# A change to a kernel

A Trainium2 kernel in raw Bass. Each change is traced through the code before it is run; then its result is given, and at the end why.

## The inputs

The reference program's inputs, by name, type and shape:

~~~text
x: float32 [8, 512, 256]
ctx_1024: float32 [8, 1024, 256]
g_xattn: float32 [1]
g_ffn: float32 [1]
L0_xattn_Wq: float32 [256, 512]
L0_xattn_Wk: float32 [256, 512]
L0_xattn_Wv: float32 [256, 512]
L0_xattn_Wo: float32 [512, 256]
L0_xattn_bo: float32 [256]
L0_ffn_router_weight: float32 [8, 256]
L0_ffn_ff_pre_act_weight: float32 [8, 1024, 256]
L0_ffn_gate_weight: float32 [8, 1024, 256]
L0_ffn_ff_post_act_weight: float32 [8, 256, 1024]
~~~

## The kernel

This version passes the check below. Parts that the changes do not touch are left out, as marked.

~~~python
from contextlib import ExitStack
import concourse.bass as bass
from concourse import mybir
from concourse.bass import ds
F32 = mybir.dt.float32
F32R = mybir.dt.float32r
BF16 = mybir.dt.bfloat16
I32 = mybir.dt.int32
U32 = mybir.dt.uint32
ALU = mybir.AluOpType
ACT = mybir.ActivationFunctionType
AX = mybir.AxisListType
P = 128
B, N, D = 8, 512, 256
M = 1024
H, DH = 8, 64
INNER = H * DH
T = B * N
KC = D // P
QT = N // P
KT = M // P
UNITS = H * QT
PAIRS = H // 2
SCALE = DH ** -0.5
LN_EPS = 1e-5
E = 8
GROUPS = P // E
GT = T // GROUPS
FF = 1024
FC = FF // P
EPS = 1.1920929e-07
CAPACITY = (T * 2 * 5 + 4 * E - 1) // (4 * E)
WEIGHT_BITS = 30
CHUNK = 256
ST = CHUNK // P
LEAST_CHUNKS = 3
MOST_CHUNKS = 2 * T // CHUNK + LEAST_CHUNKS * E
PAD = LEAST_CHUNKS * CHUNK
PIECE = 512
PIECES = 3 * KC * FF // PIECE
PER_WEIGHT = PIECES // 3
BEHIND = 3
ROWS = T + PAD
RW = D + 4
JOBS = {
# ... lines 46 to 70 left out
LN_STEPS = 6
GATE_STEPS = 27
RANK_STEPS = 5
CONSTS = 16
NEXT_FROM = 22
SLOT_OF = {job: u for u, jobs in JOBS.items() for job in jobs}
END_STEPS = 29
class Body:
    def __init__(self, b, prev, own, nxt, offset, before):
        self.b, self.prev, self.own, self.nxt, self.before = b, prev, own, nxt, before
# ... lines 81 to 99 left out
    def results(self, u):
        if u > 0:
            return self.steps[u - 1]
        return [(job, c - RING) for job, c in self.before.steps[-1]] if self.before else []
    def of(self, b):
        return Body(b, self.prev, self.own, self.nxt, self.offset, self.before)
    def place(self, job):
        if SLOT_OF[job] < NEXT_FROM:
            return self.where[job]
        return self.before.where[job] - RING
RING = Body(1, True, True, True, 0, None).end
START = Body(-1, False, False, True, RING, None)
FIRST = Body(0, False, True, True, START.end - RING, START)
MIDDLE = Body(1, True, True, True, FIRST.end - RING, None)
MIDDLE.before = MIDDLE
LAST = Body(B - 1, True, True, False, MIDDLE.end - RING, MIDDLE)
END = Body(B, True, False, False, LAST.end - RING, LAST)
assert RING % 2 == 0 and MIDDLE.end - RING == FIRST.end - RING
def at(b, per_batch, n):
    return b * per_batch + n
def until(eng, sem, value):
    if not isinstance(value, int) or value > 0:
        eng.wait_ge(sem, value)
def build(nc, x, ctx_t, g_attn, g_ffn, wq, wk, wv, wo, bo, rw_t, w1_t, wg_t, w2_t, out):
    lists = nc.dram_tensor("lists", (E * ROWS, RW), F32, kind="Internal").ap()
    weights_of = nc.dram_tensor("weights_of", (E * ROWS, 1), F32, kind="Internal").ap()
    with ExitStack() as ctx:
        def sem(name):
            return ctx.enter_context(nc.semaphore(name))
        def tile(where, name, shape, dt=F32):
            return where.enter_context(nc.sbuf_tensor(name, shape, dt))
        ident = tile(ctx, "ident", [P, P])
        tanh_g = tile(ctx, "tanh_g", [P, 2])
        assigned = tile(ctx, "assigned", [P, E, T // P])
        list_end = tile(ctx, "list_end", [P, E])
        expert_row = tile(ctx, "expert_row", [P, E])
        same_expert = tile(ctx, "same_expert", [P, P])
        before_it = tile(ctx, "before_it", [P, P])
# ... lines 138 to 156 left out
        x_sum = tile(attn, "x_sum", [P, QT, D])
        rows = tile(attn, "rows", [P, QT, RW])
        bias_o = tile(attn, "bias_o", [P, D])
        rw = tile(attn, "rw", [P, KC, E])
# ... lines 161 to 188 left out
        attn.close()
        moe = ExitStack()
        w_raw = [tile(moe, f"{n}_raw", [P, KC * FF]) for n in ("w1", "wg", "w2")]
        w_parts = [[[tile(moe, f"{n}_{part}{i}", [P, KC * FF], F32R) for n in ("w1", "wg", "w2")]
                    for part in "hl"] for i in range(2)]
        w_h, w_l = [parts[0] for parts in w_parts], [parts[1] for parts in w_parts]
        e_rows = tile(moe, "e_rows", [P, ST, RW])
        et_h = tile(moe, "et_h", [P, KC, CHUNK], F32R)
        et_l = tile(moe, "et_l", [P, KC, CHUNK], F32R)
        silu = tile(moe, "silu", [P, CHUNK])
        act_f = tile(moe, "act_f", [P, 2, CHUNK])
        act_h = tile(moe, "act_h", [P, FC, CHUNK], F32R)
        act_l = tile(moe, "act_l", [P, FC, CHUNK], F32R)
        y = tile(moe, "y", [P, ST, D])
        pad_rows = tile(moe, "pad_rows", [P, ST, RW])
        zeros = tile(moe, "zeros", [P, PAD // P, D])
        y_weight = tile(moe, "y_weight", [P, ST])
        next_token = tile(moe, "next_token", [P, ST])
        y_token = tile(moe, "y_token", [P, ST], U32)
        y_at = tile(moe, "y_at", [P, ST], U32)
        e_base = tile(moe, "e_base", [P, 1])
        by_expert = tile(moe, "by_expert", [P, GT])
        work = tile(moe, "work", [P, 5, GT])
        threshold = tile(moe, "threshold", [P, 1], I32)
        candidate = tile(moe, "candidate", [P, 1], I32)
        raised = tile(moe, "raised", [P, 1], I32)
        bit = tile(moe, "bit", [P, 1], I32)
        bit_f = tile(moe, "bit_f", [P, 1])
        counts = tile(moe, "counts", [P, 4])
        table_f = tile(moe, "table_f", [P, 3, E])
        table = tile(moe, "table", [P, 4, E], I32)
        moe.close()
        banks = ExitStack()
        scores = banks.enter_context(nc.psum_tensor("scores", [P, 2, M], F32))
        turned = banks.enter_context(nc.psum_tensor("turned", [P, KT, P], F32))
        ring = banks.enter_context(nc.psum_tensor("ring", [P, 2, 512], F32))
        banks.close()
        banks = ExitStack()
        ffn1 = banks.enter_context(nc.psum_tensor("ffn1", [P, 4, 2, CHUNK], F32))
        e_turned = banks.enter_context(nc.psum_tensor("e_turned", [P, KC, CHUNK], F32))
        ffn2 = banks.enter_context(nc.psum_tensor("ffn2", [P, ST, 512], F32))
        misc = banks.enter_context(nc.psum_tensor("misc", [P, 512], F32))
# ... lines 231 to 270 left out
        gathered = sem("gathered")
        search_seq = sem("search_seq")
        search_bits = sem("search_bits")
        counted = sem("counted")
        summed = sem("summed")
        masked = sem("masked")
        ranked = sem("ranked")
        kept = sem("kept")
        wsum_done = sem("wsum_done")
        table_done = sem("table_done")
        fw_done = sem("fw_done")
        fw_stored = sem("fw_stored")
        pads_ready = sem("pads_ready")
        pads_stored = sem("pads_stored")
        first_pads = sem("first_pads")
        w_loaded = [sem(f"w_loaded{i}") for i in range(3)]
        w_first_hi = sem("w_first_hi")
        w_hi = sem("w_hi")
        w_split = sem("w_split")
        rows_loaded = sem("rows_loaded")
        e_turned_done = sem("e_turned_done")
        et_hi = sem("et_hi")
        et_lo = sem("et_lo")
        ffn1_done = sem("ffn1_done")
        silu_done = sem("silu_done")
        act_done = sem("act_done")
# ... lines 297 to 305 left out
        added = sem("added")
        def alone(eng):
            eng.sem_inc(waited, 1)
        def wait_filled(eng, body, c):
            eng.wait_ge(filled, at(body.b, RING, c + 1))
        def wait_drained(eng, body, c):
            until(eng, drained[c % 2], at(body.b, RING // 2, c // 2 + 1))
        def wait_all_drained(eng, body, places):
            for bank in range(2):
                of_bank = [c for c in places if c % 2 == bank]
                if of_bank:
                    wait_drained(eng, body, max(of_bank))
        def batches(eng, run):
            run(START)
            run(FIRST)
            for b in range(1, B - 1):
                run(MIDDLE.of(b))
            run(LAST)
            run(END)
        def wait_hi(eng, kind, b, n):
            eng.wait_ge(hi_done[kind], at(b, hi_events[kind], n + 1))
        def of_batch(body, job, u):
            kind, i, j = job
            b = body.b
            if kind == "o":
                return (b - 1 if u < 5 else b), i
            if u >= NEXT_FROM:
                b = b + 1
            return b, {"q": i, "k": 2 * i + j, "v": 4 * i + j, "x": i}[kind]
        def load_w(eng, i, e):
            w = (w1_t, wg_t, w2_t)[i]
            k = w.shape[0] // E
            eng.dma_start(w_raw[i][:, :].rearrange("p (c n) -> p c n", c=k // P),
                          w[ds(e * k, k), :].rearrange("(c p) n -> p c n", p=P))\
                .then_inc(w_loaded[i], 16)
        def pad_lists(eng, half):
            eng.wait_ge(table_done, 1)
            with eng.Fori(half * E // 2, (half + 1) * E // 2) as e:
                n = eng.value_load(table[0:1, 2, ds(e, 1)], min_val=0, max_val=T)
                row = eng.snap(n + e * ROWS)
                eng.dma_start(lists[ds(row, CHUNK), :].rearrange("(q p) c -> p q c", p=P),
                              pad_rows[:, :, :]).then_inc(pads_stored, 16)
        block = ctx.enter_context(nc.Block())
        @block.sync
        def _(sp):
            def load_x(b, dst, s):
                sp.dma_start(dst[:, :, :], x[ds(b * N, N), :].rearrange("(q p) d -> p q d", p=P))\
                    .then_inc(s, 16)
            def load_ctx(b, half):
                src = ctx_t[ds(b * D, D), half * (M // 2):(half + 1) * (M // 2)]
                sp.dma_start(ctx_raw[:, :, :], src.rearrange("(c p) m -> p c m", p=P))\
                    .then_inc(ctx_loaded, 16)
            def store_sum(b):
                sp.dma_start(out[ds(b * N, N), :].rearrange("(q p) d -> p q d", p=P), x_sum[:, :, :])\
                    .then_inc(sum_stored, 16)
            def start():
                load_x(0, x_in, x_loaded)
                load_ctx(0, 0)
                for i, (w, dst) in enumerate(((wq, probs[:, 0, :]), (wk, probs[:, 1, :]),
                                              (wv, x_sum[:, :, :].rearrange("p q d -> p (q d)")))):
                    sp.dma_start(dst.rearrange("p (c n) -> p c n", c=KC),
                                 w.rearrange("(c p) n -> p c n", p=P)).then_inc(raw_loaded[i], 16)
                sp.dma_start(tanh_g[:, 0:1], g_attn.partition_broadcast(P)).then_inc(small_loaded, 16)
                sp.dma_start(tanh_g[:, 1:2], g_ffn.partition_broadcast(P)).then_inc(small_loaded, 16)
                sp.dma_start(bias_o[:, :], bo.partition_broadcast(P)).then_inc(small_loaded, 16)
                sp.dma_start(rw[:, :, :], rw_t.rearrange("(c p) e -> p c e", p=P))\
                    .then_inc(small_loaded, 16)
                sp.wait_ge(ctx_split, 1)
                load_ctx(0, 1)
                sp.wait_ge(consts, CONSTS)
                for e in range(E):
                    sp.dma_start(lists[e * ROWS + CHUNK:e * ROWS + PAD, :]
                                 .rearrange("(q p) c -> p q c", p=P), rows[:, 0:(LEAST_CHUNKS - 1) * ST, :])\
                        .then_inc(first_pads, 16)
            def load_wo():
                for half in range(2):
                    sp.wait_ge(weights_split, 3 + half)
                    for copy_ in range(2):
                        sp.dma_start(x_sum[copy_ * DH:(copy_ + 1) * DH, :, :],
                                     wo[half * (INNER // 2):(half + 1) * (INNER // 2), :]
                                     .rearrange("(h p) d -> p h d", p=DH))\
                            .then_inc(raw_loaded[3 + half], 16)
                sp.wait_ge(weights_split, 5)
            def run(body):
                b = body.b
                if body is START:
                    start()
                    return
                if body.nxt:
                    wait_filled(sp, body, body.place(("v", 0, 0)))
                    alone(sp)
                    load_x(b + 1, x_in, x_loaded)
                if body.prev:
                    wait_drained(sp, body, body.where[("w", 1, 3)])
                    alone(sp)
                    store_sum(b - 1)
                if body.prev:
                    sp.wait_ge(sum_stored, at(b, 16, 0))
                    alone(sp)
                    sp.wait_ge(normed[1], at(b, QT, 0))
                    alone(sp)
                else:
                    load_wo()
                if body.own:
                    load_x(b, x_sum, sum_loaded)
                if body.nxt:
                    sp.wait_ge(ctx_split, at(b, 2, 2))
                    alone(sp)
                    if body.prev:
                        wait_filled(sp, body, body.where[("l", 0, 0)])
                        alone(sp)
                    load_ctx(b + 1, 0)
                    sp.wait_ge(ctx_split, at(b, 2, 3))
                    alone(sp)
                    load_ctx(b + 1, 1)
                elif body.own:
                    wait_filled(sp, body, max(body.where[job] for job in
                                              (("q", 3, 0), ("k", 3, 1), ("v", 1, 3))))
                    alone(sp)
                    for i in range(3):
                        load_w(sp, i, 0)
            batches(sp, run)
            sp.wait_ge(pads_ready, 3)
            sp.wait_ge(w_split, PIECES)
            for i in range(3):
                load_w(sp, i, 1)
            pad_lists(sp, 0)
            sp.wait_ge(pads_stored, 16 * E)
            def load_rows(row):
                sp.dma_start(e_rows[:, :, :],
                             lists[ds(row, CHUNK), :].rearrange("(q p) c -> p q c", p=P))\
                    .then_inc(rows_loaded, 16)
            sp.wait_ge(listed, 16 * 2 * QT * B)
            def expert(e, reload):
                chunks = sp.value_load(table[0:1, 0, ds(e, 1)], min_val=LEAST_CHUNKS, max_val=T // CHUNK)
                before = sp.value_load(table[0:1, 1, ds(e, 1)], min_val=0, max_val=MOST_CHUNKS)
                with sp.Fori(0, chunks) as j:
                    free = sp.snap(before + j + 1)
                    row = sp.snap(e * ROWS + j * CHUNK)
                    sp.wait_ge(e_turned_done, free)
                    sp.wait_ge(token_seen, free)
                    alone(sp)
                    load_rows(row)
                if reload:
                    for i in range(3):
                        sp.wait_ge(w_split, at(e, PIECES, PIECES + PER_WEIGHT * (i + 1)))
                        alone(sp)
                        load_w(sp, i, e + 2)
            with sp.Fori(0, E - 2) as e:
                expert(e, True)
            with sp.Fori(E - 2, E) as e:
                expert(e, False)
            total = sp.value_load(table[0:1, 3, 0:1], min_val=LEAST_CHUNKS, max_val=MOST_CHUNKS)
            free = sp.snap(total + 1)
            all_added = sp.snap(total * (16 * ST) + 16 * ST)
            sp.wait_ge(e_turned_done, free)
            sp.wait_ge(token_seen, free)
            alone(sp)
            load_rows(0)
            sp.wait_ge(rows_loaded, 16)
            sp.wait_ge(added, all_added)
            alone(sp)
        @block.gpsimd
        def _(pool):
            def const(ins):
                ins.then_inc(consts, 1)
# ... lines 472 to 476 left out
            const(nc.gpsimd.memset(same_group[:, :], 0.0))
            const(nc.gpsimd.memset(rows[:, :, :], 0.0))
            const(nc.gpsimd.iota(rev[:, :], [[-1, E]], base=E, channel_multiplier=0,
                                 allow_small_or_imprecise_dtypes=True))
            const(nc.gpsimd.iota(token[:, :], [[P, QT]], base=0, channel_multiplier=1,
                                 allow_small_or_imprecise_dtypes=True))
            const(nc.gpsimd.iota(expert_row[:, :], [[ROWS, E]], base=0, channel_multiplier=0,
                                 allow_small_or_imprecise_dtypes=True))
            const(nc.gpsimd.iota(list_end[:, :], [[ROWS, E]], base=0, channel_multiplier=0,
                                 allow_small_or_imprecise_dtypes=True))
            pool.wait_ge(consts, 7)
            const(nc.gpsimd.iota(rows[:, :, D:D + 1], [[P, QT], [0, 1]], base=T + CHUNK,
                                 channel_multiplier=1, allow_small_or_imprecise_dtypes=True))
            const(nc.gpsimd.affine_select(out=ident[:, :], in_=ident[:, :], compare_op=ALU.is_equal,
                                          fill=0.0, base=0, pattern=[[-1, P]], channel_multiplier=1))
            const(nc.gpsimd.affine_select(out=earlier[:, :], in_=earlier[:, :],
                                          compare_op=ALU.is_gt, fill=0.0, base=0, pattern=[[1, P]],
                                          channel_multiplier=-1))
            grid = same_expert[:, :].rearrange("p (e c) -> p e c", e=E)
            const(nc.gpsimd.affine_select(out=grid, in_=grid, compare_op=ALU.is_ge, fill=0.0, base=0,
                                          pattern=[[-GROUPS, E], [0, GROUPS]], channel_multiplier=1))
            pool.wait_ge(consts, 15)
            const(nc.gpsimd.affine_select(out=grid, in_=grid, compare_op=ALU.is_ge, fill=0.0,
                                          base=GROUPS - 1, pattern=[[GROUPS, E], [0, GROUPS]],
                                          channel_multiplier=-1))
            def more_consts():
                nc.gpsimd.affine_select(out=before_it[:, :], in_=same_expert[:, :],
                                        compare_op=ALU.is_gt, fill=0.0, base=0, pattern=[[1, P]],
                                        channel_multiplier=-1).then_inc(more_done, 1)
                group = same_group[:, :].rearrange("p (e c) -> p e c", e=E)
                for k in range(E):
                    pool.wait_ge(more_done, 1 + k)
                    nc.gpsimd.affine_select(out=group, in_=group, compare_op=ALU.not_equal, fill=1.0,
                                            base=-GROUPS * k, pattern=[[0, E], [-1, GROUPS]],
                                            channel_multiplier=1).then_inc(more_done, 1)
            def split_ctx(b, half):
                part = slice(half * (M // 2), (half + 1) * (M // 2))
                pool.wait_ge(ctx_loaded, at(b, 32, 16 * (half + 1)))
                alone(pool)
                nc.gpsimd.tensor_scalar(ctx_h[:, :, part], ctx_raw[:, :, :], 1.0, 1.0,
                                        ALU.mult, ALU.mult).then_inc(ctx_hi, 1)
                pool.wait_ge(ctx_hi, at(b, 2, half + 1))
                nc.gpsimd.tensor_tensor(ctx_l[:, :, part], ctx_raw[:, :, :],
                                        ctx_h[:, :, part].bitcast(F32), ALU.subtract)\
                    .then_inc(ctx_split, 1)
            def make_pads():
                nc.gpsimd.memset(zeros[:, :, :], 0.0).then_inc(pads_ready, 1)
                nc.gpsimd.memset(pad_rows[:, :, :], 0.0).then_inc(pads_ready, 1)
                pool.wait_ge(pads_ready, 2)
                nc.gpsimd.iota(pad_rows[:, :, D:D + 1], [[P, ST], [0, 1]], base=T,
                               channel_multiplier=1, allow_small_or_imprecise_dtypes=True)\
                    .then_inc(pads_ready, 1)
            def power(which, b):
                pool.wait_ge(var_done[which], at(b, 1, 1))
                nc.gpsimd.tensor_tensor(norm[:, which, 1, :], norm[:, which, 0, :], minus_half[:, :],
                                        ALU.pow).then_inc(pow_done[which], 1)
            def normalise(which, b, src, dst):
                pool.wait_ge(ln_ready[which], at(b, 1, 1))
                alone(pool)
                for q in range(QT):
                    nc.gpsimd.tensor_scalar(dst[:, q, 0:D], src[:, q, :],
                                            norm[:, which, 4, q:q + 1], norm[:, which, 5, q:q + 1],
                                            ALU.mult, ALU.add).then_inc(normed[which], 1)
            def scatter(b, i):
                q, k = i // 2, i % 2
                if i == 0:
                    pool.wait_ge(list_row_done, at(b, 1, 1))
                    alone(pool)
                nc.gpsimd.indirect_dma_start(
                    lists[:, :], bass.IndirectOffsetOnAxis(ap=list_row[:, k, q:q + 1], axis=0),
                    rows[:, q, :], None).then_inc(listed, 16)
            def run(body):
                b = body.b
                for u in range(len(body.steps)):
                    if u % 2 == 0 and (body.own if u > 0 else body.prev):
                        pool.wait_ge(rec_done, at(b, UNITS // 2, u // 2))
                        alone(pool)
                        for n in (u - 2, u - 1):
                            k = n % 4
                            nc.gpsimd.tensor_scalar(probs[:, k, :], probs[:, k, :],
                                                    row_rec[:, k:k + 1], 1.0,
                                                    ALU.mult, ALU.mult).then_inc(scaled, 1)
                    if body is FIRST and u == 3:
                        more_consts()
                    if body is END and u == 13:
                        make_pads()
                    if body.prev:
                        if u == 8:
                            power(1, b - 1)
                        if u == 11:
                            pool.wait_ge(first_pads, 16 * E)
                            normalise(1, b - 1, x_sum, rows)
                        if body.own and u in (29, 30):
                            for k in range(QT):
                                scatter(b - 1, QT * (u - 29) + k)
                        if u == UNITS - 1:
                            pool.wait_ge(listed, at(b - 1, 16 * 2 * QT, 16 * 2 * QT))
                            alone(pool)
                    if body.own and u == 14:
                        pool.wait_ge(sum_loaded, at(b, 16, 16))
                        pool.wait_ge(bias_done, 1)
                        nc.gpsimd.tensor_tensor(
                            x_sum[:, :, :], x_sum[:, :, :],
                            bias_o[:, :].unsqueeze(1).to_broadcast([P, QT, D]), ALU.add)\
                            .then_inc(biased, 1)
                    if body.nxt:
# ... lines 583 to 587 left out
                            if body.own:
                                wait_filled(pool, body, max(body.where[job] for job in
                                                            (("k", 3, 1), ("v", 1, 3))))
                            split_ctx(b + 1, 0)
                        if u == 24:
                            split_ctx(b + 1, 1)
                if body is END:
                    for i in range(2 * QT):
                        scatter(b - 1, i)
            batches(pool, run)
            pool.wait_ge(listed, 16 * 2 * QT * B)
            pool.wait_ge(sum_stored, 16 * B)
            pool.wait_ge(pads_ready, 3)
            nc.gpsimd.dma_start(out[T:ROWS, :].rearrange("(q p) d -> p q d", p=P), zeros[:, :, :])\
                .then_inc(added, 16)
            nc.gpsimd.dma_start(weights_of.rearrange("(e t) o -> e (t o)", e=E)[:, T:ROWS],
                                zeros[0:E, 0:PAD // D, :].rearrange("p q d -> p (q d)"))\
                .then_inc(added, 16)
            pool.wait_ge(added, 16 * ST)
            pool.wait_ge(fw_stored, 16 * E)
            pool.wait_ge(pads_stored, 16 * E)
            def gather(g):
                pool.wait_ge(token_done, g + 1)
                alone(pool)
                for st in range(ST):
                    nc.gpsimd.indirect_dma_start(
                        y_weight[:, st:st + 1], None, weights_of[:, :],
                        bass.IndirectOffsetOnAxis(ap=y_at[:, st:st + 1], axis=0))\
                        .then_inc(weight_here, 16)
            def scatter_add(g):
                pool.wait_ge(added, g * (16 * ST) + 16 * ST)
                for st in range(ST):
                    pool.wait_ge(y_done[st], g + 2)
                    alone(pool)
                    nc.gpsimd.indirect_dma_start(
                        out[:, :], bass.IndirectOffsetOnAxis(ap=y_token[:, st:st + 1], axis=0),
                        y[:, st, :], None, compute_op=ALU.add).then_inc(added, 16)
            pool.wait_ge(table_done, 1)
            with pool.Fori(0, E) as e:
                chunks = pool.value_load(table[0:1, 0, ds(e, 1)], min_val=LEAST_CHUNKS,
                                         max_val=T // CHUNK)
                before = pool.value_load(table[0:1, 1, ds(e, 1)], min_val=0,
                                         max_val=MOST_CHUNKS)
                with pool.Fori(0, chunks) as j:
                    g = pool.snap(before + j)
                    gather(g)
                    scatter_add(g)
        def passes(out_, st, mv, start, stop):
            (sh, sl), (mh, ml) = st, mv
            nc.tensor.matmul(out_, sh, mh, start=start, stop=False)
            nc.tensor.matmul(out_, sh, ml, start=False, stop=False)
            return nc.tensor.matmul(out_, sl, mh, start=False, stop=stop)
        @block.tensor
        def _(pe):
# ... lines 642 to 644 left out
            def make_scores(body, u):
                b, pair, q = body.b, u // (2 * QT), u // 2 % QT
                buf, toks = pair % 2, slice(q * P, (q + 1) * P)
                if q == 0:
                    wait_all_drained(pe, body, [body.place(("q", pair, 0))] +
                                     [body.place(("k", pair, keys)) for keys in range(2)])
                until(pe, exp_done, at(b, UNITS, u))
                for n, (st, mv) in enumerate(((q_h, k_h), (q_h, k_l), (q_l, k_h))):
                    for half in range(2):
                        cols = slice(half * 512, (half + 1) * 512)
                        for ab in range(2):
                            head = slice(ab * DH, (ab + 1) * DH)
                            last = nc.tensor.matmul(scores[:, ab, cols], st[head, buf, toks],
                                                    mv[head, buf, cols], start=n == 0, stop=n == 2)
                            if n == 2 and half == 1:
                                last.then_inc(scores_done, 1)
            def turn(body, n):
                pe.wait_ge(scaled, at(body.b, UNITS, n + 1))
                for j in range(2):
                    until(pe, pt_lo, at(body.b, 2 * UNITS, 2 * n - 1 + j))
                    for kt in range(4 * j, 4 * j + 4):
                        last = nc.tensor.transpose(turned[:, kt, :],
                                                   probs[:, n % 4, kt * P:(kt + 1) * P], ident[:, :])
                    last.then_inc(turned_done, 1)
            def wait_for_job(body, u, what):
# ... lines 670 to 677 left out
                if kind == "w":
                    if body is FIRST and j == 0:
                        pe.wait_ge(weights_split, 5)
                    o = ("o", H * i + H // 2 + 1 + j // 2 * 2, 0)
# ... lines 682 to 684 left out
                if what in (("v", 0, 0), ("k", 0, 1)):
                    pe.wait_ge(ctx_split, at(b + 1, 2, 1 + j))
                    if body is START and kind == "v":
                        pe.wait_ge(weights_split, 3)
                if kind == "q" and i == 0:
                    reads = [body.where[("x", 0, 0)], body.where[("x", 1, 0)]]
                    if body is START:
                        pe.wait_ge(weights_split, 1)
                if kind == "h":
# ... lines 694 to 761 left out
            def run(body):
                for u, jobs in enumerate(body.steps):
                    if body.own and u % 2 == 0:
                        make_scores(body, u)
                    if body.prev if u < 2 else body.own:
                        turn(body, u - 2)
                    for what, c in jobs:
                        reads = wait_for_job(body, u, what)
                        wait_all_drained(pe, body, reads + [c - 2])
                        do_job(what, ring[:, c % 2, :])
# ... lines 772 to 779 left out
            pe.wait_ge(more_done, E + 1)
            pe.wait_ge(table_done, 1)
            turns = pe.value_load(table[0:1, 3, 1:2], min_val=1, max_val=WEIGHT_BITS)
            with pe.Fori(0, turns) as i:
                pe.wait_ge(counted, i + 1)
                nc.tensor.matmul(misc[:, 0:1], same_expert[:, :], counts[:, 0:1],
                                 start=True, stop=True).then_inc(summed, 1)
            pe.wait_ge(masked, 1)
            nc.tensor.matmul(misc[:, 0:1], same_expert[:, :], counts[:, 1:2], start=True, stop=True)
# ... lines 789 to 791 left out
            nc.tensor.matmul(misc[:, GT:2 * GT], same_group[:, :], work[:, 3, :],
                             start=True, stop=True).then_inc(wsum_done, 1)
            def turn_rows(loaded):
                pe.wait_ge(rows_loaded, loaded)
                for kc in range(KC):
                    for st in range(ST):
                        last = nc.tensor.transpose(e_turned[:, kc, st * P:(st + 1) * P],
                                                   e_rows[:, st, kc * P:(kc + 1) * P], ident[:, :])
                last.then_inc(e_turned_done, 1)
            def up(g, c, parity):
                pe.wait_ge(act_done, g * FC + c + 1)
                for i in range(2):
                    for kc in range(KC):
                        cols = slice(kc * FF + c * P, kc * FF + (c + 1) * P)
                        last = passes(ffn1[:, c % 4, i, :],
                                      (w_h[parity][i][:, cols], w_l[parity][i][:, cols]),
                                      (et_h[:, kc, :], et_l[:, kc, :]), kc == 0, kc == KC - 1)
                last.then_inc(ffn1_done, 1)
            def down(g, c, parity):
                pe.wait_ge(act_lo, g * FC + c + 1)
                for st in range(ST):
                    if c == 0:
                        pe.wait_ge(y_done[st], g + 1)
                    toks, cols = slice(st * P, (st + 1) * P), slice(c * D, (c + 1) * D)
                    last = passes(ffn2[:, st, 0:D], (act_h[:, c, toks], act_l[:, c, toks]),
                                  (w_h[parity][2][:, cols], w_l[parity][2][:, cols]),
                                  c == 0, c == FC - 1)
                    if c == FC - 1:
                        last.then_inc(ffn2_done, 1)
            def chunk(g, parity, follows):
                pe.wait_ge(et_lo, g + 1)
                for c in range(FC):
                    up(g, c, parity)
                    if c == 0 and follows:
                        down(g - 1, FC - 1, parity)
                    if c == FC - 2:
                        turn_rows(g * 16 + 32)
                    if c >= BEHIND:
                        down(g, c - BEHIND, parity)
                for c in range(FC - BEHIND, FC - 1):
                    down(g, c, parity)
            turn_rows(16)
            with pe.Fori(0, E // 2) as pair:
                for parity in range(2):
# ... lines 836 to 840 left out
                    with pe.Fori(1, chunks) as j:
                        chunk(pe.snap(before + j), parity, True)
                    down(pe.snap(before + chunks - 1), FC - 1, parity)
        @block.scalar
        def _(act):
            act.sem_inc(y_done[0], 1)
            def hi(dst, src):
                return nc.scalar.activation(dst, src, ACT.Copy)
            def split_raw(i, raw, dst, loads):
                act.wait_ge(raw_loaded[i], 16 * loads)
                hi(dst, raw).then_inc(raw_hi, 1)
# ... lines 852 to 876 left out
            def high_turned(b, n):
                toks = slice((n // 2 % 2) * P, (n // 2 % 2 + 1) * P)
                for j in range(2):
                    act.wait_ge(turned_done, at(b, 2 * UNITS, 2 * n + j + 1))
                    keys = slice(4 * j, 4 * j + 4)
                    hi(pt_h[:, n % 2, keys, toks], turned[:, keys, :]).then_inc(pt_hi, 1)
            def exponent(b, n):
                k = n % 4
                act.wait_ge(neg_done, at(b, UNITS, n + 1))
                nc.scalar.activation(probs[:, k, :], scores[:, n % 2, :], ACT.Exp,
                                     bias=neg_max[:, k:k + 1], accum_out=row_sum[:, k:k + 1])\
                    .then_inc(exp_done, 1)
            def run(body):
                b = body.b
                for u in range(len(body.steps)):
# ... lines 892 to 903 left out
                    if body.prev and u == 21:
                        wait_drained(act, body, body.where[("l", 0, 0)])
                        nc.scalar.activation(gate[:, 1, :, :], gate[:, 0, :, :], ACT.Exp)\
                            .then_inc(gate_exp, 1)
                    if body is END and u == 8:
                        wait_filled(act, body, body.where[("w", 1, 3)])
                        for i in range(3):
                            act.wait_ge(w_loaded[i], 16)
                            hi(w_h[0][i][:, :], w_raw[i][:, :]).then_inc(w_first_hi, 1)
                    if body is START and u in (19, 23):
                        flat = x_sum[:, :, :].rearrange("p q d -> p (q d)")
                        parts = (wq_h, probs[:, 0, :]), (wk_h, probs[:, 1, :]), (wv_h, flat)
                        for i in ((0,) if u == 19 else (1, 2)):
                            dst, raw = parts[i]
                            split_raw(i, raw, dst[:, :, :].rearrange("p c n -> p (c n)"), 1)
                    if body is FIRST and u in (5, 9):
                        half = (u - 5) // 4
                        part = slice(half * 4, half * 4 + 4)
                        act.wait_ge(raw_loaded[3 + half], 16 * 2)
                        hi(wo_x[DH:P, part, :], x_sum[DH:P, :, :])
                        hi(wo_h[:, part, :], x_sum[:, :, :]).then_inc(raw_hi, 1)
            act.wait_ge(small_loaded, 64)
            nc.scalar.activation(tanh_g[:, :], tanh_g[:, :], ACT.Tanh).then_inc(tanh_done, 1)
            batches(act, run)
            act.wait_ge(pads_ready, 3)
            pad_lists(act, 1)
            act.wait_ge(fw_done, 1)
            for e in range(E):
                act.dma_start(weights_of[e * ROWS:e * ROWS + T, :]
                              .rearrange("(c k) o -> c (k o)", k=GT),
                              by_expert[e * GROUPS:(e + 1) * GROUPS, :]).then_inc(fw_stored, 16)
            def finish(n):
                act.wait_ge(weight_here, n * (16 * ST))
                act.wait_ge(ffn2_done, n * ST)
                act.wait_ge(added, n * (16 * ST))
                nc.scalar.activation(y[:, 0, :], ffn2[:, 0, 0:D], ACT.Copy,
                                     scale=y_weight[:, 0:1]).then_inc(y_done[0], 1)
            def high_piece(e, parity, p):
                i, cols = p // PER_WEIGHT, slice(p % PER_WEIGHT * PIECE, (p % PER_WEIGHT + 1) * PIECE)
                if p % PER_WEIGHT == 0:
                    act.wait_ge(w_loaded[i], at(e, 16, 32))
                    alone(act)
                hi(w_h[1 - parity][i][:, cols], w_raw[i][:, cols]).then_inc(w_hi, 1)
            def chunk(g, follows, e=None, parity=None, pieces=()):
# ... lines 948 to 961 left out
            hi(et_h[:, :, :], e_turned[:, :, :]).then_inc(et_hi, 1)
            act.wait_ge(table_done, 1)
            def expert(e, parity, first, second):
                chunks = act.value_load(table[0:1, 0, ds(e, 1)], min_val=LEAST_CHUNKS,
                                        max_val=T // CHUNK)
                before = act.value_load(table[0:1, 1, ds(e, 1)], min_val=0, max_val=MOST_CHUNKS)
                chunk(act.snap(before + 0), False, e, parity, first)
                chunk(act.snap(before + 1), True, e, parity, second)
                with act.Fori(2, chunks) as j:
                    chunk(act.snap(before + j), True)
                finish(act.snap(before + chunks))
            first, second = range(PIECES // 2), range(PIECES // 2, PIECES)
            with act.Fori(0, E // 2 - 1) as pair:
                for parity in range(2):
                    expert(2 * pair + parity, parity, first, second)
# ... lines 977 to 979 left out
        def _(v):
# ... lines 981 to 983 left out
            def lo(dst, src, hi_part):
                return nc.vector.tensor_tensor(dst, src, hi_part.bitcast(F32), ALU.subtract)
            def split_raw(i, raw, dst, hi_part):
                v.wait_ge(raw_hi, i + 1)
                lo(dst, raw, hi_part).then_inc(weights_split, 1)
            def layer(which, b, src, part):
                var, y0, w0, w1, scale, shift = (norm[:, which, k, :] for k in range(6))
                def after(n):
                    v.wait_ge(ln_seq[which], at(b, LN_STEPS, n))
# ... lines 993 to 996 left out
                if part == 2:
                    after(2)
                    alone(v)
                    for q in range(QT):
                        last = nc.vector.bn_aggr(mean_var[:, which, q, :], stats[:, which, q, :])
# ... lines 1002 to 1022 left out
                def step(ins):
                    ins.then_inc(gate_seq, 1)
                def wide(t):
                    return t.unsqueeze(2).to_broadcast([P, QT, E])
                def twice(t):
                    return t.unsqueeze(1).to_broadcast([P, 2, QT])
# ... lines 1029 to 1089 left out
            def place_rows(body, c):
                b = body.b - 1
                def after(n):
                    v.wait_ge(rank_seq, at(b, RANK_STEPS, n))
                bank = ring[:, c % 2, :]
                wait_filled(v, body, c)
                nc.vector.tensor_tensor(gate[:, 7, :, :],
                                        bank[:, 0:QT * E].rearrange("p (q e) -> p q e", e=E),
                                        list_end[:, :].unsqueeze(1).to_broadcast([P, QT, E]),
                                        ALU.add).then_inc(rank_seq, 1)
                nc.vector.tensor_copy(rows[:, :, D], token[:, :]).then_inc(rank_seq, 1)
                after(2)
                nc.vector.tensor_tensor(list_end[:, :], list_end[:, :],
# ... lines 1103 to 1161 left out
            def highest(b, n):
                k = n % 4
                v.wait_ge(scores_done, at(b, UNITS, n + 1))
                nc.vector.tensor_reduce(
                    neg_max[:, k:k + 1], scores[:, n % 2, :].rearrange("p (a c) -> p a c", a=2),
                    AX.XY, ALU.max, negate=True).then_inc(neg_done, 1)
            def low_turned(b, n, j):
                keys, toks = slice(4 * j, 4 * j + 4), slice((n // 2 % 2) * P, (n // 2 % 2 + 1) * P)
                v.wait_ge(pt_hi, at(b, 2 * UNITS, 2 * n + j + 1))
                lo(pt_l[:, n % 2, keys, toks], turned[:, keys, :],
                   pt_h[:, n % 2, keys, toks]).then_inc(pt_lo, 1)
# ... lines 1173 to 1244 left out
            def own(ins):
                ins.then_inc(search_seq, 1)
# ... lines 1247 to 1270 left out
            nc.vector.tensor_tensor(table[:, 1, :], table_f[:, 1, :], table_f[:, 0, :], ALU.subtract)
            nc.vector.tensor_copy(table[:, 3, 0:1], table_f[:, 1, E - 1:E]).then_inc(table_done, 1)
            own(nc.vector.memset(threshold[:, :], 0))
            own(nc.vector.memset(bit_f[:, :], float(1 << (WEIGHT_BITS - 1))))
# ... lines 1275 to 1278 left out
            v.wait_ge(search_seq, 13)
            v.wait_ge(table_done, 1)
            turns = v.value_load(table[0:1, 3, 1:2], min_val=1, max_val=WEIGHT_BITS)
            with v.Fori(0, turns) as i:
                def after(n):
                    v.wait_ge(search_bits, i * 5 + n)
                def step(ins):
                    ins.then_inc(search_bits, 1)
# ... lines 1287 to 1331 left out
            def finish(n):
                v.wait_ge(weight_here, n * (16 * ST))
                v.wait_ge(ffn2_done, n * ST + 1)
                v.wait_ge(added, n * (16 * ST))
                nc.vector.tensor_scalar(y[:, 1, :], ffn2[:, 1, 0:D], y_weight[:, 1:2], None,
                                        ALU.mult).then_inc(y_done[1], 1)
            def see_tokens(loaded):
                v.wait_ge(rows_loaded, loaded)
                nc.vector.tensor_copy(next_token[:, :], e_rows[:, :, D]).then_inc(token_seen, 1)
            def low_rows(n):
                v.wait_ge(et_hi, n)
                lo(et_l[:, :, :], e_turned[:, :, :], et_h[:, :, :]).then_inc(et_lo, 1)
            def low_piece(e, parity, p):
                i, cols = p // PER_WEIGHT, slice(p % PER_WEIGHT * PIECE, (p % PER_WEIGHT + 1) * PIECE)
                v.wait_ge(w_hi, at(e, PIECES, p + 1))
                alone(v)
                lo(w_l[1 - parity][i][:, cols], w_raw[i][:, cols], w_h[1 - parity][i][:, cols])\
                    .then_inc(w_split, 1)
            def chunk(g, follows, e=None, parity=None, pieces=()):
                for c in range(FC):
# ... lines 1352 to 1362 left out
                    if c == 4:
                        v.wait_ge(added, g * (16 * ST) + 16 * ST)
                        v.wait_ge(token_seen, g + 2)
                        nc.vector.tensor_copy(y_token[:, :], next_token[:, :]).then_inc(token_copied, 1)
# ... lines 1367 to 1373 left out
            low_rows(1)
            v.wait_ge(table_done, 1)
            def expert(e, parity, first, second):
                chunks = v.value_load(table[0:1, 0, ds(e, 1)], min_val=LEAST_CHUNKS,
                                      max_val=T // CHUNK)
                before = v.value_load(table[0:1, 1, ds(e, 1)], min_val=0, max_val=MOST_CHUNKS)
                v.wait_ge(base_done, e + 1)
                chunk(v.snap(before + 0), False, e, parity, first)
                chunk(v.snap(before + 1), True, e, parity, second)
                with v.Fori(2, chunks) as j:
                    chunk(v.snap(before + j), True)
                finish(v.snap(before + chunks))
                nc.vector.tensor_scalar(e_base[:, :], e_base[:, :], float(ROWS), None, ALU.add)\
                    .then_inc(base_done, 1)
# ... lines 1388 to 1393 left out
def kernel(x, ctx_1024, g_xattn, g_ffn, L0_xattn_Wq, L0_xattn_Wk, L0_xattn_Wv, L0_xattn_Wo,
# ... lines 1395 to 1398 left out
    from concourse.bass_utils import run_bass_kernel_spmd
    def flat(a, rows):
        return np.ascontiguousarray(np.asarray(a)).reshape(rows, -1)
    def turned(a):
        return np.swapaxes(np.asarray(a), -1, -2)
# ... lines 1404 to 1415 left out
    args = {name: nc.dram_tensor(name, a.shape, mybir.dt.from_np(a.dtype), kind="ExternalInput").ap()
            for name, a in arrays.items()}
    out = nc.dram_tensor("out", (ROWS, D), F32, kind="ExternalOutput").ap()
# ... lines 1419 to 1422 left out
~~~

## The check

Each version is built for the chip and then run in the instruction-level simulator with its race detector on. The run must end, and the outputs must be finite and agree with the reference within bounds. A version can fail by a data race, a semaphore race, a deadlock, NaN or inf, wrong values, a read of memory that it has not written, or a refusal by the build. The simulator fills memory that was never written with NaN and refuses most reads of bytes that still belong to an earlier tile.

## Change 1, to the kernel above

~~~diff
--- before.py
+++ after.py
@@ -122,6 +122,7 @@
         eng.wait_ge(sem, value)
 def build(nc, x, ctx_t, g_attn, g_ffn, wq, wk, wv, wo, bo, rw_t, w1_t, wg_t, w2_t, out):
     lists = nc.dram_tensor("lists", (E * ROWS, RW), F32, kind="Internal").ap()
+    pads = nc.dram_tensor("pads", (N, RW), F32, kind="Internal").ap()
     weights_of = nc.dram_tensor("weights_of", (E * ROWS, 1), F32, kind="Internal").ap()
     with ExitStack() as ctx:
         def sem(name):
@@ -200,7 +201,6 @@
         act_h = tile(moe, "act_h", [P, FC, CHUNK], F32R)
         act_l = tile(moe, "act_l", [P, FC, CHUNK], F32R)
         y = tile(moe, "y", [P, ST, D])
-        pad_rows = tile(moe, "pad_rows", [P, ST, RW])
         zeros = tile(moe, "zeros", [P, PAD // P, D])
         y_weight = tile(moe, "y_weight", [P, ST])
         next_token = tile(moe, "next_token", [P, ST])
@@ -280,8 +280,8 @@
         table_done = sem("table_done")
         fw_done = sem("fw_done")
         fw_stored = sem("fw_stored")
-        pads_ready = sem("pads_ready")
-        pads_stored = sem("pads_stored")
+        zeros_ready = sem("zeros_ready")
+        lists_padded = sem("lists_padded")
         first_pads = sem("first_pads")
         w_loaded = [sem(f"w_loaded{i}") for i in range(3)]
         w_first_hi = sem("w_first_hi")
@@ -338,13 +338,6 @@
             eng.dma_start(w_raw[i][:, :].rearrange("p (c n) -> p c n", c=k // P),
                           w[ds(e * k, k), :].rearrange("(c p) n -> p c n", p=P))\
                 .then_inc(w_loaded[i], 16)
-        def pad_lists(eng, half):
-            eng.wait_ge(table_done, 1)
-            with eng.Fori(half * E // 2, (half + 1) * E // 2) as e:
-                n = eng.value_load(table[0:1, 2, ds(e, 1)], min_val=0, max_val=T)
-                row = eng.snap(n + e * ROWS)
-                eng.dma_start(lists[ds(row, CHUNK), :].rearrange("(q p) c -> p q c", p=P),
-                              pad_rows[:, :, :]).then_inc(pads_stored, 16)
         block = ctx.enter_context(nc.Block())
         @block.sync
         def _(sp):
@@ -373,10 +366,14 @@
                 sp.wait_ge(ctx_split, 1)
                 load_ctx(0, 1)
                 sp.wait_ge(consts, CONSTS)
-                for e in range(E):
-                    sp.dma_start(lists[e * ROWS + CHUNK:e * ROWS + PAD, :]
-                                 .rearrange("(q p) c -> p q c", p=P), rows[:, 0:(LEAST_CHUNKS - 1) * ST, :])\
-                        .then_inc(first_pads, 16)
+                sp.dma_start(pads.rearrange("(q p) c -> p q c", p=P), rows[:, :, :])\
+                    .then_inc(first_pads, 16)
+            def pad_lists(b):
+                part = lists.rearrange("(e r) c -> e r c", e=E)[:, b * N:(b + 1) * N, :]
+                until(sp, lists_padded, at(b, 16, 0))
+                alone(sp)
+                sp.dma_start(part, pads.unsqueeze(0).to_broadcast([E, N, RW]))\
+                    .then_inc(lists_padded, 16)
             def load_wo():
                 for half in range(2):
                     sp.wait_ge(weights_split, 3 + half)
@@ -408,6 +405,9 @@
                     load_wo()
                 if body.own:
                     load_x(b, x_sum, sum_loaded)
+                    if body is FIRST:
+                        sp.wait_ge(first_pads, 16)
+                    pad_lists(b)
                 if body.nxt:
                     sp.wait_ge(ctx_split, at(b, 2, 2))
                     alone(sp)
@@ -425,12 +425,9 @@
                     for i in range(3):
                         load_w(sp, i, 0)
             batches(sp, run)
-            sp.wait_ge(pads_ready, 3)
             sp.wait_ge(w_split, PIECES)
             for i in range(3):
                 load_w(sp, i, 1)
-            pad_lists(sp, 0)
-            sp.wait_ge(pads_stored, 16 * E)
             def load_rows(row):
                 sp.dma_start(e_rows[:, :, :],
                              lists[ds(row, CHUNK), :].rearrange("(q p) c -> p q c", p=P))\
@@ -519,13 +516,6 @@
                 nc.gpsimd.tensor_tensor(ctx_l[:, :, part], ctx_raw[:, :, :],
                                         ctx_h[:, :, part].bitcast(F32), ALU.subtract)\
                     .then_inc(ctx_split, 1)
-            def make_pads():
-                nc.gpsimd.memset(zeros[:, :, :], 0.0).then_inc(pads_ready, 1)
-                nc.gpsimd.memset(pad_rows[:, :, :], 0.0).then_inc(pads_ready, 1)
-                pool.wait_ge(pads_ready, 2)
-                nc.gpsimd.iota(pad_rows[:, :, D:D + 1], [[P, ST], [0, 1]], base=T,
-                               channel_multiplier=1, allow_small_or_imprecise_dtypes=True)\
-                    .then_inc(pads_ready, 1)
             def power(which, b):
                 pool.wait_ge(var_done[which], at(b, 1, 1))
                 nc.gpsimd.tensor_tensor(norm[:, which, 1, :], norm[:, which, 0, :], minus_half[:, :],
@@ -541,6 +531,8 @@
                 q, k = i // 2, i % 2
                 if i == 0:
                     pool.wait_ge(list_row_done, at(b, 1, 1))
+                    alone(pool)
+                    pool.wait_ge(lists_padded, at(b, 16, 16))
                     alone(pool)
                 nc.gpsimd.indirect_dma_start(
                     lists[:, :], bass.IndirectOffsetOnAxis(ap=list_row[:, k, q:q + 1], axis=0),
@@ -559,12 +551,12 @@
                     if body is FIRST and u == 3:
                         more_consts()
                     if body is END and u == 13:
-                        make_pads()
+                        nc.gpsimd.memset(zeros[:, :, :], 0.0).then_inc(zeros_ready, 1)
                     if body.prev:
                         if u == 8:
                             power(1, b - 1)
                         if u == 11:
-                            pool.wait_ge(first_pads, 16 * E)
+                            pool.wait_ge(first_pads, 16)
                             normalise(1, b - 1, x_sum, rows)
                         if body.own and u in (29, 30):
                             for k in range(QT):
@@ -597,7 +589,7 @@
             batches(pool, run)
             pool.wait_ge(listed, 16 * 2 * QT * B)
             pool.wait_ge(sum_stored, 16 * B)
-            pool.wait_ge(pads_ready, 3)
+            pool.wait_ge(zeros_ready, 1)
             nc.gpsimd.dma_start(out[T:ROWS, :].rearrange("(q p) d -> p q d", p=P), zeros[:, :, :])\
                 .then_inc(added, 16)
             nc.gpsimd.dma_start(weights_of.rearrange("(e t) o -> e (t o)", e=E)[:, T:ROWS],
@@ -605,7 +597,6 @@
                 .then_inc(added, 16)
             pool.wait_ge(added, 16 * ST)
             pool.wait_ge(fw_stored, 16 * E)
-            pool.wait_ge(pads_stored, 16 * E)
             def gather(g):
                 pool.wait_ge(token_done, g + 1)
                 alone(pool)
@@ -925,8 +916,6 @@
             act.wait_ge(small_loaded, 64)
             nc.scalar.activation(tanh_g[:, :], tanh_g[:, :], ACT.Tanh).then_inc(tanh_done, 1)
             batches(act, run)
-            act.wait_ge(pads_ready, 3)
-            pad_lists(act, 1)
             act.wait_ge(fw_done, 1)
             for e in range(E):
                 act.dma_start(weights_of[e * ROWS:e * ROWS + T, :]
~~~

### Trace

1. The hunks in order.
 - Adds DRAM `pads`, (512, 260).
 - Drops SBUF tile `pad_rows`, 2*260*4 = 2080 bytes per partition; later `moe` tiles move down.
 - Semaphores `pads_ready` and `pads_stored` become `zeros_ready` and `lists_padded`.
 - Deletes the shared `pad_lists(eng, half)`, which held `eng.wait_ge(table_done, 1)`.
 - sync `start()`: eight DMAs into `lists` become one from `rows` to `pads`; a new `pad_lists(b)` broadcasts `pads` into `lists`.
 - sync `run`: calls `pad_lists(b)` for own bodies, with a `first_pads` wait in FIRST.
 - sync tail: drops the `pads_ready` wait, the `pad_lists(sp, 0)` call and the `pads_stored` wait.
 - gpsimd: drops `make_pads`, adds a `lists_padded` wait in `scatter`, sets the `first_pads` threshold to 16, keeps the `zeros` memset, waits on `zeros_ready`, drops the `pads_stored` wait.
 - scalar: drops the `pads_ready` wait and `pad_lists(act, 1)`.

2. `pads` contents. `rows` is zeroed, then column D gets `base=T + CHUNK` with pattern `[P, QT]`, so row q*128+p holds 4352 + q*128 + p, that is 4352 to 4863. ROWS is 4096 + 768 = 4864, so every id is within `out` and one expert's `weights_of` block. The DMA waits `consts` at 16 first. Pool's later write to `rows`, in `normalise`, waits `first_pads` at 16; one DMA gives exactly 16. The DRAM bytes are therefore written before the first broadcast, which follows `sp.wait_ge(first_pads, 16)` in FIRST.

3. Coverage. For b = 0 the broadcast fills rows 0 to 511 of each of eight lists; b = 1 fills 512 to 1023; b = 7 fills 3584 to 4095. Rows 4096 to 4863 stay unwritten. Does a load reach them? `chunks` has `max_val=T // CHUNK` = 16, so the last row loaded is 16*256 - 1 = 4095. The least is 3 chunks, rows 0 to 767, also filled.

4. Repeated indices. List row r gets token 4352 + (r mod 512). A 256-row chunk starts at a multiple of 256, so its pad tokens are distinct, and a `scatter_add` of 128 rows never repeats a pad destination. Different chunks may repeat one, but `pool.wait_ge(added, g * (16 * ST) + 16 * ST)` separates them. Pad weights at T to ROWS are still zeroed from `zeros`.

5. Broadcast operands. Destination [8, 512, 260], source step 0 over 8 then 512 by 260. Both sides are DRAM, the same dtype, on an HWDGE queue. A repeating source is permitted by the Trainium skill's DMA page ("DMA: Bandwidth & Descriptors"), and the destination names each element once. With outer dim 8 there are at most 8 engines with at most 512 runs each, far from 65,535.

6. Order of pad and scatter. Could a broadcast land over a scattered row? After batch b a list holds at most (b+1)*512 entries, so scatter(b) writes below that row. It waits `lists_padded` at 16(b+1): 16 for b = 0, 64 for b = 3, 128 for b = 7. `pad_lists(b+1)` may be in flight then, but starts at row (b+1)*512. Bytes are disjoint.

7. Semaphore `lists_padded`. Could increments of two broadcasts mix? Each is issued after `until(sp, lists_padded, at(b, 16, 0))`: none for b = 0, 16 for b = 1, 112 for b = 7. Only one is in flight at a time, so 16(b+1) means that broadcasts 0 to b landed. The final count is 128, from FIRST, six MIDDLE and LAST. END's scatter(7) waits 128, which is reached. No cycle: a broadcast waits only on its predecessor.

8. SBUF shift. `zeros` is 6144 bytes and now starts where `pad_rows` started, so it lies within the bytes that Pool wrote at the same step before. Its memset stays at END u = 13. `by_expert`, `work` and the table tiles move down 2080 bytes over attention tiles whose layout is partly left out; nothing printed shows a conflict.

9. Removed waits on gpsimd and scalar. Pool still has `pool.wait_ge(table_done, 1)` before its value loads. Scalar still has `act.wait_ge(table_done, 1)` before `expert`, and `fw_done` before its DMAs. `pads_stored` guarded writes that no longer exist. `zeros_ready` reaches 1 from the one memset. These all have their replacement.

10. Removed waits on sync. The old tail ran `pad_lists(sp, 0)`, whose first line is `eng.wait_ge(table_done, 1)`. The new tail is: `sp.wait_ge(w_split, PIECES)` (12), three `load_w(sp, i, 1)`, `sp.wait_ge(listed, 16 * 2 * QT * B)` (1024), then `sp.value_load(table[0:1, 0, ds(e, 1)], ...)` for e = 0. No `table_done` wait remains in the sync block, which is printed whole. Is the read of `table` still ordered after Vector's write some other way?

11. Test by `listed`. Reaching 1024 needs scatter(7), which needs `list_row_done` from Vector. In the print, the table conversions, ending in `nc.vector.tensor_copy(table[:, 3, 0:1], ...).then_inc(table_done, 1)`, come after the batch code. Nothing printed makes scatter(7) wait for them. `listed` does not order the read.

12. Test by `w_split`. Its first 12 counts are Vector's low halves of expert 0's weights. Their position is left out. The matching high halves are in Scalar's END body at u = 8 (`w_first_hi`), and sync issues the next loads on this count ahead of its former table wait, which suggests the counts complete in Vector's END work, before the table. Were they after `table_done` in Vector's stream, the read would be covered; this cannot be closed from the print.

13. Further waits. `e_turned_done` and `token_seen` come inside the loop, after both value loads of `chunks` and `before`. The sync loads `load_w(sp, i, 1)` touch only `w_raw`. So no printed line orders the sync reads of `table` for e = 0 after Vector's writes. The scatters take some microseconds, so the value read is probably already right by then. The missing order is what the detector would meet, rather than bytes of an earlier tile or a wrong count.

14. Weighing. The padding scheme itself holds: coverage, unique tokens, semaphore counts and operand shapes all agree. The one open fault is the sync queue's `value_load` from `table`, which lost its only explicit wait along with the deleted helper. Forecast: a data race on `table` between Vector and the sync engine, with a pass possible only if the hidden `w_split` counts follow the table writes.

Verdict before the run: it fails with a data race (chance of passing: 32 in 100).

### Result

The version failed with a data race.

~~~text
RaceCondition: Single-core race (core 0)
READ(table) without proper synchronization with prior op WRITE(table) which is DVE instruction #1785, but this READ is only synchronized with DVE instructions through #1778.
Prior Instruction I-18816 : DVE TensorScalarPtr wait:S[search_seq]>=6 out=[dt.int32@table_set:[[32, 128], [1, 8]]] in=[dt.int32@table_set+24:[[32, 128], [1, 8]], 3] op0=AluOpType.max reverse0=False op1=AluOpType.bypass reverse1=False apply_transpose=False is_tensor_scalar_addr=False is_scalar_tensor_tensor=False is_tensor_tensor_scan=False negate_second_output=False  update:S[search_seq]++1
Current Instruction I-255 :  SP TensorLoad out=[R[SP_tmp_load_table_250]] in=[dt.int32@table_set:R[SP_tmp_253][[32, 1], [1, 1]], dt.int32@table_set:R[SP_tpb_base_hi][[32, 1], [1, 1]]] 
~~~

## Trying a fix

Step 10 found it: the sync tail's first `value_load` of `table` is SP I-255. It is ordered only through DVE #1778, before #1785 (I-18816). The deleted `pad_lists(sp, 0)` held the needed `table_done` wait; one before the loops covers every sync read.

~~~diff
--- before.py
+++ after.py
@@ -434,4 +434,5 @@
                     .then_inc(rows_loaded, 16)
             sp.wait_ge(listed, 16 * 2 * QT * B)
+            sp.wait_ge(table_done, 1)
             def expert(e, reload):
                 chunks = sp.value_load(table[0:1, 0, ds(e, 1)], min_val=LEAST_CHUNKS, max_val=T // CHUNK)
~~~

Vector raises `table_done` on its `tensor_copy` into row 3, the same wait that Pool and Scalar use before their reads, so I-255 and the later sync loads are ordered. The kernel above waited on it in sync as well, after the same `load_w` calls, so a deadlock is unlikely. What remains open is the 2080-byte shift of the later `moe` tiles, where the first race may have hidden another; a pass is much likelier. Chance of passing: 87 in 100.

The patched version passed the check.

The run confirms that sync's reads of `table` needed an order after Vector's writes, which the wait for `table_done` gives; the patched version was not run on a chip. The patch cures the fault. It gives up no part of the change. The row loads come after the `value_load`s of `table` in any case, and the `load_w(sp, i, 1)` calls still precede the wait. The pass also meets the forecast's doubt about the tile shift, as far as the simulator checks it.

## Why change 1 failed

The rule is in the message: a read of `table` must be synchronized with the earlier write. Before the change, sync's own call of `pad_lists` supplied that order for every later `value_load`; `lists_padded`, `w_split` and `listed` do not stand in for it.

The Trainium skill's architecture page says engines run in parallel and synchronize only through semaphores, so a chip could load what `table` held before that write, and sync would then loop or wait by wrong counts; no run shows how often.

The trace in hindsight. The deciding steps are 10, which found that the deleted helper carried sync's `table_done` wait, and 11 to 13, which looked for another order.

Step 12 rested on left-out lines and inferred that the `w_split` counts come before the table; the race settles that no sync wait ahead of the read covers the write. Step 13's "probably already right by then" is a guess on timing that no run shows. Step 7's "a broadcast waits only on its predecessor" is too narrow: the first broadcast waits for `first_pads`, and each comes after the earlier waits in sync's queue. The fault does not turn on it.

To carry over. When a change deletes a semaphore wait, alone or inside a helper, list the later accesses that relied on it, on each engine that ran it and on any engine that waits on that one, and check that some other wait, chain of waits or explicit drain still orders each of them after the accesses that it must follow.
